# A change to a kernel

A Trainium2 kernel in raw Bass. Each change is traced through the code before it is run; then its result is given, and at the end why.

## The inputs

The reference program's inputs, by name, type and shape:

~~~text
x: float32 [32, 256, 256]
ctx_1024: float32 [32, 256, 256]
L0_xattn_Wq: float32 [256, 256]
L0_xattn_Wk: float32 [256, 256]
L0_xattn_Wv: float32 [256, 256]
L1_xattn_norm1_w: float32 [256]
L1_xattn_norm1_b: float32 [256]
L1_xattn_norm2_w: float32 [256]
L1_xattn_norm2_b: float32 [256]
L1_xattn_norm3_w: float32 [256]
L1_xattn_norm3_b: float32 [256]
L1_xattn_gamma1: float32 [256]
L1_xattn_gamma2: float32 [256]
L1_xattn_fc1_w: float32 [4, 256]
L1_xattn_fc1_b: float32 [4]
L1_xattn_fc2_w: float32 [256, 4]
L1_xattn_fc2_b: float32 [256]
~~~

## The kernel

This version passes the check below. Parts that the changes do not touch are left out, as marked.

~~~python
from contextlib import ExitStack
import concourse.bass as bass
from concourse import mybir
F32 = mybir.dt.float32
BF16 = mybir.dt.bfloat16
I32 = mybir.dt.int32
ALU = mybir.AluOpType
ACT = mybir.ActivationFunctionType
AX = mybir.AxisListType
P = 128
B = 32
N = 256
D = 256
NT = N // P
DC = D // P
TILES = B * NT
NH = 16
DK = D // NH
H = 4
U = H + 2
EPS = 1e-5
VW = 32
SCALE1 = float(D) ** -0.5
RSQRT_SEED = float(0x5F3759DF)
NEWTON = 3
NCHAIN = 9 + 3 * NEWTON
SLOTS_L = ((0, 1, 3), (3, 1, 2), (5, 1, 1))
SLOTS_R = ((0, 3, 2), (1, 3, 2), (2, 1, 1))
QUADS = B // 4
SLOT = 64
SU = 6 * U
CO = 2 * H + 2
SC = 6 * CO
HP = [(8 * o + 2 * i + e, 8 * o + 2 * i + e + 2) for o in range(2) for e in range(2) for i in (0, 2)]
NHP = len(HP)
COLS = {}
# ... lines 37 to 41 left out
NPAR = _n
def build(nc, x, ctx, x0t, c0t, wqt, wkt, wvt, params, out):
    stack = ExitStack()
    def sb(name, shape, dt=F32):
        return stack.enter_context(nc.sbuf_tensor(name, shape, dt))
    def sem(name):
        return stack.enter_context(nc.semaphore(name))
    psum = stack.enter_context(nc.psum_tensor("psum", [P, 8 * 512], F32))
    bank = [psum[:, 512 * i:512 * (i + 1)] for i in range(8)]
    def tiles(ap, w=256):
        return ap[:, 0:2 * w].rearrange("p (a b) -> p a b", a=2)
    par = sb("par", [P, NPAR])
    ident = sb("ident", [P, P])
    identb = sb("identb", [P, P], BF16)
    sel = sb("sel", [2 * VW, NT * P], BF16)
    meanw = sb("meanw", [P, P])
    scalew = sb("scalew", [P, P])
# ... lines 59 to 61 left out
    kTm = sb("kTm", [P, 2, 2, N])
    v1 = sb("v1", [P, NT, NH, VW])
    hmax = sb("hmax", [P, 4, NT])
    hsum = sb("hsum", [P, NT, NH])
# ... lines 66 to 74 left out
    XT, FT = sb("XT", [P, 2, DC, N]), sb("FT", [P, 2, DC, N])
    Fall = sb("Fall", [P, B * DC * N])
    nmax = sb("nmax", [P, 2, NT])
    E = sb("E", [P, 2, NT * N])
    PT = sb("PT", [P, 2, NT * N])
    V1 = sb("V1", [P, 4, NT, H + 1])
    OA = sb("OA", [P, QUADS, NT, 4, H + 1])
    a5c = sb("a5c", [P, DC, H + 1])
    MT = sb("MT", [P, DC, U])
    prodQ = sb("prodQ", [P, DC, (H + 1) ** 2])
    prodK = sb("prodK", [P, DC, U * U])
    Q = sb("Q", [P, (H + 1) ** 2])
    K = sb("K", [P, U * U])
# ... lines 88 to 100 left out
    cutR = wkT[:, :, :].rearrange("p c d -> p (c d)")[:, 0:TILES * U].rearrange("p (t k) -> p t k", k=U)
    sU = sb("sU", [P, 2, TILES, SLOT], BF16)
    sC = sb("sC", [P, TILES, SLOT], BF16)
    co = sb("co", [P, TILES, CO])
    Rt = sb("Rt", [P, DC, CO])
    Rcut = sb("Rcut", [P, DC, CO])
    stR = sb("stR", [P, DC, 2, SLOT], BF16)
    RT = sb("RT", [P, DC * P], BF16)
    sT = sb("sT", [P, 2, 2 * NT * P], BF16)
    nm2 = sb("nm2", [P, 2, 2, VW], BF16)
    nm2T = sb("nm2T", [2 * VW, 2, P], BF16)
    PT2 = sb("PT2", [P, 4, 2, NT * N])
    big = PT2[:, :, :, :].rearrange("p a m n -> p (a m n)")
    o2T = wqT
    OB = sb("OB", [P, TILES, U])
    rB = sb("rB", [P, TILES])
    cT = sb("cT", [P, 2, NT * P], BF16)
    fin = sb("fin", [P, 4, DC * N])
    oT = fin[:, 0:2, :]
    def c_(name, i=None, w=None):
        a, b = COLS[name]
        return par[:, a:b] if i is None else par[:, a + i:a + i + 1]
    par_in, q_in, k_in, v_in = sem("par_in"), sem("q_in"), sem("k_in"), sem("v_in")
    consts = sem("consts")
    q_mm, k_mm, v_mm = sem("q_mm"), sem("k_mm"), sem("v_mm")
    qT_ok, kT_ok, v1_ok = sem("qT_ok"), sem("kT_ok"), sem("v1_ok")
    s0_mm, max0_ok, exp0_ok = sem("s0_mm"), sem("max0_ok"), sem("exp0_ok")
    p0_mm, o0_mm = sem("p0_mm"), sem("o0_mm")
    oT_ok = [sem("oT_first"), sem("oT_second")]
    ot_mm = sem("ot_mm")
    pt0_ok = [sem("pt0_even"), sem("pt0_odd")]
    hsum_ok, tgt2_ok = sem("hsum_ok"), sem("tgt2_ok")
    c_in = [sem(f"c_in{j}") for j in range(4)]
    x_in = [sem(f"x_in{j}") for j in range(4)]
    y_ok, bn_ok = sem("y_ok"), sem("bn_ok")
    stat_ok, z_ok = sem("stat_ok"), sem("z_ok")
    xt_mm, yt_mm, XT_ok, FT_ok = sem("xt_mm"), sem("yt_mm"), sem("XT_ok"), sem("FT_ok")
    f_saved = [sem(f"f_saved{j}") for j in range(2)]
    s_mm, v_mm1, max_ok, exp_ok = sem("s_mm"), sem("v_mm1"), sem("max_ok"), sem("exp_ok")
    V1_ok, p_mm, PT_ok, o_mm, o_saved = sem("V1_ok"), sem("p_mm"), sem("PT_ok"), sem("o_mm"), sem("o_saved")
    alg = sem("alg")
    mean_mm, qk_mm, gelu_ok = sem("mean_mm"), sem("qk_mm"), sem("gelu_ok")
    r_mm, rt_ok, zero_ok = sem("r_mm"), sem("rt_ok"), sem("zero_ok")
    st_mm, sT_ok, right_ok = sem("st_mm"), sem("sT_ok"), sem("right_ok")
    s2_mm, max2_ok, m_mm, m_ok, s2m_mm = sem("s2_mm"), sem("max2_ok"), sem("m_mm"), sem("m_ok"), sem("s2m_mm")
    exp2_ok, o2_mm, o2_saved = sem("exp2_ok"), sem("o2_mm"), sem("o2_saved")
    o2T_ok, back_mm = sem("o2T_ok"), sem("back_mm")
    ct_mm, cT_ok, f_mm, fin_ok = sem("ct_mm"), sem("cT_ok"), sem("f_mm"), sem("fin_ok")
    out_done = [sem(f"out_done{j}") for j in range(4)]
    x_d = x.rearrange("b (p t) d -> b p (t d)", t=NT)
    c_d = ctx.rearrange("b (p t) d -> b p (t d)", t=NT)
    out_d = out.rearrange("b p c n -> b p (c n)")
    def phase(eng, step, first, last, g0, g1):
        for i in range(first, 4 * g0):
            step(i, i % 4, i // 4)
        with eng.Fori(g0, g1) as g:
            for j in range(4):
                step(g * 4 + j, j, g)
        for i in range(4 * g1, last):
            step(i, i % 4, i // 4)
    PAIRS = B // 2
    def live(i, k):
        return not isinstance(i, int) or 0 <= i + k < B
    def later(i, k):
        return not isinstance(i, int) or i + k >= 0
    ALG = {}
    def slots(to, w, place):
        a, step, n = place
        return to[:, :, 0:6 * w].rearrange("p t (s k) -> p t s k", k=w)[:, :, a:a + step * (n - 1) + 1:step, :]
    def repeated(v, n):
        return v.unsqueeze(2).to_broadcast([P, v.shape[1], n, v.shape[2]])
    def EH(n):
        return E[:, n, :] if n < 2 else PT2[:, 0, n - 2, :]
    SBANK = ((bank[3], bank[4]), (bank[2], bank[7]))
    def couple(v, q, t, half):
        first = 8 * q + 4 * t + 2 * half
        return v[:, first:first + 2, :].rearrange("p m r -> p (m r)")
    block = stack.enter_context(nc.Block())
    @block.sync
    def _(sp):
        sp.dma_start(par[:, :], params).then_inc(par_in, 16)
        for dst, src, arrived in ((x0T, x0t, q_in), (wqT, wqt, q_in), (c0T, c0t, k_in), (wkT, wkt, k_in),
                                  (wvT, wvt, v_in)):
            sp.dma_start(dst[:, :, :], src).then_inc(arrived, 16)
        def step(i, j, g):
            if live(i, 6):
                slot = (j + 6) % 4
                if later(i, 2):
                    sp.wait_ge(z_ok, 4 * (i + 3))
                sp.dma_start(cN[:, slot, :], c_d[i + 6, :, :]).then_inc(c_in[slot], 16)
                sp.dma_start(xN[:, slot, :], x_d[i + 6, :, :]).then_inc(x_in[slot], 16)
            if live(i, 1):
                sp.wait_ge(FT_ok, 2 * (i + 2))
                sp.dma_start(Fall[:, bass.ds((i + 1) * (DC * N), DC * N)],
                             FT[:, (j + 1) % 2, :, :].rearrange("p c n -> p (c n)"))\
                    .then_inc(f_saved[(j + 1) % 2], 16)
        phase(sp, step, -6, B, 1, 6)
        for s in f_saved:
            sp.wait_ge(s, 16 * (B // 2))
        for b in range(B):
            sp.wait_ge(fin_ok, b + 1)
            sp.dma_start(out_d[b, :, :], fin[:, b % 4, :]).then_inc(out_done[b % 4], 16)
        for s in out_done:
            sp.wait_ge(s, 16 * (B // 4))
    @block.vector
    def _(dve):
        count = [0]
        def link(ins, name=None):
            ins.then_inc(alg, 1)
            count[0] += 1
            dve.wait_ge(alg, count[0])
            if name:
                ALG[name] = count[0]
        def left_cuts(v, left, to, w):
            link(dve.tensor_copy(slots(to, w, SLOTS_L[0]), repeated(v, 3)))
            link(dve.tensor_tensor(left, v, to[:, :, 0:w], ALU.subtract))
            link(dve.tensor_copy(slots(to, w, SLOTS_L[1]), repeated(left, 2)))
            link(dve.tensor_tensor(to[:, :, 5 * w:6 * w], left, to[:, :, 3 * w:4 * w], ALU.subtract))
        def right_cuts(v, left, to, w):
            link(dve.tensor_copy(slots(to, w, SLOTS_R[0]), repeated(v, 2)))
            link(dve.tensor_copy(to[:, :, 5 * w:6 * w], v))
            link(dve.tensor_tensor(left, v, to[:, :, 0:w], ALU.subtract))
            link(dve.tensor_copy(slots(to, w, SLOTS_R[1]), repeated(left, 2)))
            link(dve.tensor_tensor(to[:, :, 2 * w:3 * w], left, to[:, :, w:2 * w], ALU.subtract))
# ... lines 225 to 242 left out
        for e, m in enumerate(("even", "odd")):
            dve.tensor_scalar(kTm[:, e, :, :], tiles(bank[1]), c_(m), None, ALU.mult).then_inc(kT_ok, 1)
        dve.wait_ge(qk_mm, 1)
        link(dve.tensor_copy(Q[:, :], bank[7][:, 0:(H + 1) ** 2]))
        link(dve.tensor_copy(K[:, :], bank[7][:, 64:64 + U * U]), "QK")
        for p in range(NHP + 1):
            if p < NHP:
# ... lines 250 to 252 left out
                for m in range(2):
                    dve.tensor_reduce(hmax[:, 2 * (p % 2) + m, :], tiles(SBANK[p % 2][m]), AX.X, ALU.max, negate=True)\
                        .then_inc(max0_ok, 1)
            if p >= 1:
# ... lines 257 to 260 left out
        dve.wait_ge(o0_mm, NHP)
        dve.tensor_copy(oT[:, 1, :], bank[1][:, :]).then_inc(oT_ok[1], 1)
        dve.wait_ge(ot_mm, 1)
        for t in range(NT):
# ... lines 265 to 271 left out
        def rsqrt(v, y, t, chain):
            chain(dve.tensor_scalar(y.bitcast(I32), v.bitcast(I32), 1, None, ALU.logical_shift_right))
            chain(dve.tensor_scalar(y.bitcast(I32), y.bitcast(I32), -1.0, RSQRT_SEED, ALU.mult, ALU.add))
            for _ in range(NEWTON):
                chain(dve.tensor_tensor(t, y, y, ALU.mult))
                chain(dve.scalar_tensor_tensor(t, t, -0.5, v, ALU.mult, ALU.mult))
                chain(dve.scalar_tensor_tensor(y, t, 1.5, y, ALU.add, ALU.mult))
        def output_operand(part):
            if part == 0:
                link(dve.tensor_tensor(g12[:, :], c_("g1"), c_("g2"), ALU.mult))
                for c in range(DC):
                    link(dve.tensor_scalar(Rt[:, c, 0:H], a5[:, c, 0:H], c_("g2", c), None, ALU.mult))
                    link(dve.tensor_scalar(Rt[:, c, H:CO], MT[:, c, :], g12[:, c:c + 1], None, ALU.mult))
                    link(dve.scalar_tensor_tensor(Rt[:, c, CO - 1:CO], a5[:, c, H:H + 1], c_("g2", c),
                                                  Rt[:, c, CO - 1:CO], ALU.mult, ALU.add))
                dve.wait_ge(zero_ok, 4)
            else:
                left_cuts(Rt[:, :, :], Rcut[:, :, :], stR[:, :, part - 1, :], CO)
                ALG["stR"] = count[0]
        def step(i, j, g):
            if isinstance(i, int) and 1 <= i <= 3:
                output_operand(i - 1)
            if live(i, 4):
# ... lines 295 to 300 left out
                if m == 1:
                    done = [(2 * g + (j + 4) // 2) * NCHAIN]
                    def inc(ins):
                        ins.then_inc(stat_ok, 1)
                        done[0] = done[0] + 1
                    def chain(ins):
                        inc(ins)
                        dve.wait_ge(stat_ok, done[0])
# ... lines 309 to 313 left out
                    inc(dve.tensor_tensor(apart, half[:, :, 1:2], half[:, :, 4:5], ALU.subtract))
                    inc(dve.tensor_tensor(total, half[:, :, 1:2], half[:, :, 4:5], ALU.add))
                    chain(dve.tensor_tensor(squares, half[:, :, 2:3], half[:, :, 5:6], ALU.add))
                    inc(dve.tensor_scalar(nmean[:, pr, :], mv[:, 0, :], -0.5, None, ALU.mult))
                    chain(dve.tensor_tensor(apart, apart, apart, ALU.mult))
                    chain(dve.scalar_tensor_tensor(vps[:, pr, :], mv[:, 1, :], D / 4.0, mv[:, 2, :], ALU.mult, ALU.add))
                    chain(dve.tensor_scalar(vps[:, pr, :], vps[:, pr, :], 1.0 / D, EPS, ALU.mult, ALU.add))
                    rsqrt(vps[:, pr, :], rstd[:, pr, :], nwt[:, pr, :], chain)
            if live(i, 0):
                dve.wait_ge(s_mm, i + 1)
                if later(i, -2):
                    dve.wait_ge(exp_ok, 2 * i - 2)
                dve.tensor_reduce(nmax[:, j % 2, :], tiles(bank[2 + j % 2]), AX.X, ALU.max, negate=True)\
                    .then_inc(max_ok, 1)
                dve.wait_ge(v_mm1, i + 1)
# ... lines 329 to 339 left out
        def spread(ap, w):
            return ap.unsqueeze(2).to_broadcast([P, TILES, w])
        def quadratic(dst, v, m, n):
            w = big[:, 0:TILES * n * n].rearrange("p (t j i) -> p t j i", t=TILES, j=n)
            link(dve.tensor_tensor(w, v.unsqueeze(2).to_broadcast([P, TILES, n, n]),
                                   m.rearrange("p (j i) -> p j i", j=n).unsqueeze(1).to_broadcast([P, TILES, n, n]),
                                   ALU.mult))
            link(dve.tensor_reduce(dst, w, AX.X, ALU.add))
        dve.wait_ge(o_saved, B)
        oa = OA[:, :, :, :, :].rearrange("p q t i k -> p (q t i) k")
        ut = u[:, :, :]
        link(dve.reciprocal(rA[:, :].unsqueeze(2), oa[:, :, H:H + 1]))
        link(dve.tensor_tensor(hpre[:, :, :], oa[:, :, 0:H], spread(rA[:, :], H), ALU.mult))
        link(dve.tensor_tensor(hpre[:, :, :], hpre[:, :, :], c_("fc1b").unsqueeze(1).to_broadcast([P, TILES, H]),
                               ALU.add), "hpre")
        dve.wait_ge(gelu_ok, 1)
        quadratic(W5[:, :, :], ha[:, :, :], Q[:, :], H + 1)
        link(dve.tensor_tensor(W5[:, :, :], W5[:, :, :], ha[:, :, :], ALU.mult))
        link(dve.tensor_reduce(var[:, :], W5[:, :, :], AX.X, ALU.add))
        link(dve.tensor_scalar(var[:, :], var[:, :], EPS, None, ALU.add))
        rsqrt(var[:, :], r3[:, :], t3[:, :], link)
        link(dve.tensor_tensor(ut[:, :, 0:H + 1], ha[:, :, :], spread(r3[:, :], H + 1), ALU.mult), "u")
        quadratic(uK[:, :, :], ut, K[:, :], U)
        dve.wait_ge(zero_ok, 8)
        left_cuts(uK[:, :, :], cut[:, :, 0:U], sU[:, 0, :, :], U)
        ALG["left"] = count[0]
        def maxima(p):
            r = p % 2
            dve.wait_ge(s2_mm, p + 1)
            if p >= 2:
                dve.wait_ge(m_mm, p - 1)
            dve.tensor_reduce(nm2[:, r, :, 0:NT], psum[:, 1024 * r:1024 * (r + 1)].rearrange("p (m t k) -> p m t k", m=2, t=NT),
                              AX.X, ALU.max, negate=True).then_inc(max2_ok, 1)
        def collected(q):
            dve.wait_ge(o2_mm, q + 1)
            if q >= 2:
                dve.wait_ge(back_mm, q - 1)
            dve.tensor_copy(o2T[:, q % 2, :], bank[6][:, 0:N]).then_inc(o2T_ok, 1)
        def returned(q):
            dve.wait_ge(back_mm, q + 1)
            dve.tensor_copy(OB[:, 8 * q:8 * (q + 1), :],
                            bank[7][:, 0:NT * P].rearrange("p (t k) -> p t k", k=VW)[:, :, 0:U]).then_inc(o2_saved, 1)
        for p in range(PAIRS):
            maxima(p)
            if p % 2 == 1 and p >= 3:
                collected((p - 3) // 2)
            if p % 2 == 0 and p >= 4:
                returned((p - 4) // 2)
        collected(QUADS - 1)
        returned(QUADS - 2)
        returned(QUADS - 1)
        dve.wait_ge(o2_saved, QUADS)
        ob = OB[:, :, :]
        link(dve.reciprocal(rB[:, :].unsqueeze(2), ob[:, :, U - 1:U]))
        link(dve.tensor_tensor(co[:, :, H:CO - 1], ob[:, :, 0:H + 1], spread(rB[:, :], H + 1), ALU.mult))
        link(dve.tensor_copy(co[:, :, 0:H], ha[:, :, 0:H]))
        right_cuts(co[:, :, :], cut[:, :, :], sC[:, :, :], CO)
        ALG["sC"] = count[0]
        for b in range(B):
            dve.wait_ge(f_mm, b + 1)
            if b >= 4:
                dve.wait_ge(out_done[b % 4], 16 * (b // 4))
            dve.tensor_tensor(fin[:, b % 4, :], bank[b % 4], Fall[:, b * (DC * N):(b + 1) * (DC * N)], ALU.add)\
                .then_inc(fin_ok, 1)
    @block.gpsimd
    def _(pool):
        pool.memset(ident[:, :], 0.0).then_inc(consts, 1)
        pool.memset(identb[:, :], 0.0).then_inc(consts, 1)
        pool.memset(sel[:, :], 0.0).then_inc(consts, 1)
        pool.wait_ge(consts, 3)
        pool.affine_select(out=ident[:, :], in_=ident[:, :], compare_op=ALU.not_equal, fill=1.0, base=0,
                           pattern=[[-1, P]], channel_multiplier=1).then_inc(consts, 1)
        pool.affine_select(out=identb[:, :], in_=identb[:, :], compare_op=ALU.not_equal, fill=1.0, base=0,
                           pattern=[[-1, P]], channel_multiplier=1).then_inc(consts, 1)
        for m in range(2):
            if m == 1:
                pool.wait_ge(consts, 6)
            pool.affine_select(out=sel[:, :], in_=sel[:, :], compare_op=ALU.not_equal, fill=1.0, base=-VW * m,
                               pattern=[[-1, NT], [0, P]], channel_multiplier=1).then_inc(consts, 1)
        pool.memset(meanw[:, :], 1.0 / D).then_inc(consts, 1)
        pool.memset(scalew[:, :], SCALE1).then_inc(consts, 1)
        pool.memset(v1[:, :, :, DK:DK + 1], 1.0).then_inc(consts, 1)
        pool.memset(V1[:, :, :, H:H + 1], 1.0).then_inc(consts, 1)
        pool.memset(v1[:, :, :, DK + 1:VW], 0.0).then_inc(consts, 1)
        pool.memset(ha[:, :, H:H + 1], 1.0).then_inc(zero_ok, 1)
        pool.memset(u[:, :, U - 1:U], 1.0).then_inc(zero_ok, 1)
        pool.memset(co[:, :, CO - 1:CO], 1.0).then_inc(zero_ok, 1)
        pool.memset(stR[:, :, :, :], 0.0).then_inc(zero_ok, 1)
        pool.memset(nm2[:, :, :, :], 0.0).then_inc(zero_ok, 1)
        for side in range(2):
            pool.memset(sU[:, side, :, SU:SLOT], 0.0).then_inc(zero_ok, 1)
        pool.memset(sC[:, :, SC:SLOT], 0.0).then_inc(zero_ok, 1)
        def step(i, j, g):
# ... lines 433 to 437 left out
            if live(i, 5):
                slot = (j + 5) % 4
                use = g * 4 + j + 5 - slot
                if isinstance(i, int) and i + 5 == 0:
                    pool.wait_ge(tgt2_ok, NT)
                pool.wait_ge(x_in[slot], use * 4 + 16)
                pool.tensor_tensor(xN[:, slot, :], xN[:, slot, :], tgt2[:, :, :].rearrange("p t d -> p (t d)"),
                                   ALU.add).then_inc(y_ok, 1)
            if live(i, 3):
                for t in range(2 * NT):
# ... lines 448 to 450 left out
                    pool.tensor_scalar(dst[:, zslot, cols], src[:, zslot, cols], nmean[:, pair, k:k + 1],
                                       rstd[:, pair, k:k + 1], ALU.add, ALU.mult).then_inc(z_ok, 1)
        phase(pool, step, -5, B, 1, 6)
        pool.wait_ge(alg, ALG["u"])
        pool.wait_ge(zero_ok, 8)
        to = sU[:, 1, :, :]
        def rlink(ins):
            ins.then_inc(right_ok, 1)
        rlink(pool.tensor_copy(slots(to, U, SLOTS_R[0]), repeated(u[:, :, :], 2)))
        rlink(pool.tensor_copy(to[:, :, 5 * U:6 * U], u[:, :, :]))
        pool.wait_ge(right_ok, 2)
        rlink(pool.tensor_tensor(cutR[:, :, :], u[:, :, :], to[:, :, 0:U], ALU.subtract))
        pool.wait_ge(right_ok, 3)
        rlink(pool.tensor_copy(slots(to, U, SLOTS_R[1]), repeated(cutR[:, :, :], 2)))
        pool.wait_ge(right_ok, 4)
        rlink(pool.tensor_tensor(to[:, :, 2 * U:3 * U], cutR[:, :, :], to[:, :, U:2 * U], ALU.subtract))
    @block.scalar
    def _(act):
        act.wait_ge(q_mm, 1)
        act.activation(qT[:, :, :], tiles(bank[0]), ACT.Copy, scale=float(DK) ** -0.5).then_inc(qT_ok, 1)
        act.wait_ge(v_mm, 1)
        act.wait_ge(consts, 10)
        for t in range(NT):
            act.activation(v1[:, t, :, 0:DK], bank[2][:, t * D:(t + 1) * D].rearrange("p (h k) -> p h k", h=NH),
                           ACT.Copy).then_inc(v1_ok, 1)
        for p in range(NHP + 1):
            if p == 6:
                act.wait_ge(o0_mm, NHP // 2)
                act.activation(oT[:, 0, :], bank[0][:, :], ACT.Copy).then_inc(oT_ok[0], 1)
            if p < NHP:
                for m in range(2):
# ... lines 482 to 485 left out
                    for t in range(NT):
                        act.activation(EH(n)[:, t * N:(t + 1) * N], SBANK[p % 2][m][:, t * N:(t + 1) * N], ACT.Exp,
                                       bias=hmax[:, n, t:t + 1]).then_inc(exp0_ok, 1)
            if p >= 1:
                act.wait_ge(p0_mm, 2 * p - 1)
                if p >= 2:
                    act.wait_ge(o0_mm, p - 1)
                act.activation(PT[:, 0, :], bank[5][:, :], ACT.Copy).then_inc(pt0_ok[0], 1)
        def step(i, j, g):
            n = (j + 1) % 2
            if live(i, 1):
                act.wait_ge(yt_mm, i + 2)
                if later(i, -1):
                    act.wait_ge(s_mm, i)
                    act.wait_ge(f_saved[n], (g * 4 + j + 1 - n) * 8)
                for c in range(DC):
                    act.activation(FT[:, n, c, :], bank[1][:, c * N:(c + 1) * N], ACT.Identity,
# ... lines 503 to 508 left out
            if live(i, 0):
# ... lines 510 to 512 left out
                for t in range(NT):
                    act.activation(E[:, j % 2, t * N:(t + 1) * N], bank[2 + j % 2][:, t * N:(t + 1) * N], ACT.Exp,
                                   bias=nmax[:, j % 2, t:t + 1]).then_inc(exp_ok, 1)
            if live(i, -1):
                act.wait_ge(p_mm, i)
                if later(i, -3):
                    act.wait_ge(o_mm, i - 2)
                act.activation(PT[:, n, :], bank[4 + n][:, :], ACT.Copy).then_inc(PT_ok, 1)
        phase(act, step, -1, B + 1, 1, 7)
        act.wait_ge(r_mm, 1)
        act.activation(RT[:, :], bank[5][:, 0:DC * P // 2].bitcast(BF16), ACT.Copy).then_inc(rt_ok, 1)
        act.wait_ge(alg, ALG["hpre"])
        act.activation(ha[:, :, 0:H], hpre[:, :, :], ACT.Gelu).then_inc(gelu_ok, 1)
        def turned(p):
            act.wait_ge(st_mm, p + 1)
            if p >= 2:
                act.wait_ge(s2_mm, p - 1)
            act.activation(sT[:, p % 2, :], bank[4][:, 0:NT * P].bitcast(BF16), ACT.Copy).then_inc(sT_ok, 1)
        def maxima_turned(p):
            act.wait_ge(m_mm, p + 1)
            if p >= 2:
                act.wait_ge(s2m_mm, p - 1)
            act.activation(nm2T[:, p % 2, :], bank[5][0:2 * VW, 0:P // 2].bitcast(BF16), ACT.Copy).then_inc(m_ok, 1)
        def weights(p):
            act.wait_ge(s2m_mm, p + 1)
            if p >= 4:
                act.wait_ge(o2_mm, p // 2 - 1)
            act.activation(PT2[:, p % 4, :, :].rearrange("p m n -> p (m n)"),
                           psum[:, 1024 * (p % 2):1024 * (p % 2 + 1)], ACT.Exp).then_inc(exp2_ok, 1)
        turned(0)
        turned(1)
        for p in range(PAIRS):
            maxima_turned(p)
            if p + 2 < PAIRS:
                turned(p + 2)
            weights(p)
        for p in range(PAIRS):
            act.wait_ge(ct_mm, p + 1)
            if p >= 2:
                act.wait_ge(f_mm, 2 * p - 2)
            act.activation(cT[:, p % 2, :], bank[4 + p % 2][:, 0:NT * P // 2].bitcast(BF16), ACT.Copy).then_inc(cT_ok, 1)
    @block.tensor
    def _(pe):
        pe.wait_ge(par_in, 16)
        pe.wait_ge(consts, 9)
        a5 = c_("a5").rearrange("p (c k) -> p c k", c=DC)
        for c in range(DC):
            last = pe.matmul(bank[6][:, 0:H + 1], meanw[:, :], a5[:, c, :], start=c == 0, stop=c == DC - 1)
        last.then_inc(mean_mm, 1)
        for arrived, n, w, src, b, done in ((q_in, 32, wqT, x0T, 0, q_mm), (k_in, 32, wkT, c0T, 1, k_mm)):
            pe.wait_ge(arrived, n)
            for o in range(2):
                for c in range(DC):
                    last = pe.matmul(bank[b][:, o * N:(o + 1) * N], w[:, c, o * P:(o + 1) * P], src[:, c, :],
# ... lines 567 to 583 left out
        for p in range(NHP + 2):
            if p < NHP:
                if p >= 2:
                    pe.wait_ge(exp0_ok, 4 * (p - 1))
                for t in range(NT):
                    for m, h in enumerate(HP[p]):
                        o, q, e = h // 8, 32 * ((h % 8) // 2), h % 2
                        last = pe.matmul(SBANK[p % 2][m][:, t * N:(t + 1) * N], qT[q:q + 32, o, t * P:(t + 1) * P],
                                         kTm[q:q + 32, e, o, :], start=True, stop=True)
                last.then_inc(s0_mm, 1)
            if 1 <= p <= NHP:
# ... lines 595 to 597 left out
                for m in range(2):
                    pe.wait_ge(exp0_ok, 4 * (p - 1) + 2 * (m + 1))
                    n = 2 * ((p - 1) % 2) + m
                    for k in range(NT):
                        for t in range(NT):
                            last = pe.transpose(bank[5 + m][:, k * N + t * P:k * N + (t + 1) * P],
                                                EH(n)[:, t * N + k * P:t * N + (k + 1) * P], ident[:, :])
                    last.then_inc(p0_mm, 1)
            if p >= 2:
# ... lines 607 to 610 left out
                for k in range(NT):
                    for m, h in enumerate(HP[p - 2]):
                        four, row = h // 4, VW * (h % 4)
                        last = pe.matmul(bank[four // 2][row:row + VW, (four % 2) * N:(four % 2 + 1) * N],
                                         v1[:, k, h, :], PT[:, m, k * N:(k + 1) * N],
                                         start=k == 0, stop=k == NT - 1, skip_group_check=True)
                last.then_inc(o0_mm, 1)
        for group in range(NH // 4):
            pe.wait_ge(oT_ok[group // 2], 1)
            for t in range(NT):
                last = pe.transpose(bank[5 + t][:, group * P:(group + 1) * P],
                                    oT[:, group // 2, (group % 2) * N + t * P:(group % 2) * N + (t + 1) * P], ident[:, :])
        last.then_inc(ot_mm, 1)
        fc1 = fc1s
        def step(i, j, g):
            n = (j + 1) % 2
            if live(i, 1):
# ... lines 628 to 631 left out
                for b, z, done in ((0, zc, xt_mm), (1, zy, yt_mm)):
                    for c in range(DC):
                        for t in range(NT):
                            last = pe.transpose(bank[b][:, c * N + t * P:c * N + (t + 1) * P],
                                                z[:, (j + 1) % 4, t * D + c * P:t * D + (c + 1) * P], ident[:, :])
                    last.then_inc(done, 1)
            if live(i, 0):
# ... lines 639 to 654 left out
            if live(i, -1):
# ... lines 656 to 658 left out
                for k in range(NT):
                    for t in range(NT):
                        last = pe.transpose(bank[4 + n][:, k * N + t * P:k * N + (t + 1) * P],
                                            E[:, n, t * N + k * P:t * N + (k + 1) * P], ident[:, :])
                last.then_inc(p_mm, 1)
            if live(i, -2):
# ... lines 665 to 669 left out
                    pe.wait_ge(alg, ALG["QK"])
                for t in range(NT):
                    for k in range(NT):
                        last = pe.matmul(bank[7][:, t * (H + 1):(t + 1) * (H + 1)],
                                         PT[:, j % 2, k * N + t * P:k * N + (t + 1) * P], V1[:, (j + 2) % 4, k, :],
                                         start=k == 0, stop=k == NT - 1)
                last.then_inc(o_mm, 1)
        phase(pe, step, -1, B + 2, 1, 7)
        pe.wait_ge(PT_ok, B)
        pe.wait_ge(alg, ALG["stR"])
        for c in range(DC):
            last = pe.transpose(bank[5][:, c * P // 2:(c + 1) * P // 2].bitcast(BF16),
                                stR[:, c, :, :].rearrange("p m r -> p (m r)"), identb[:, :])
        last.then_inc(r_mm, 1)
        pe.wait_ge(rt_ok, 1)
        def turn(p):
            if p >= 1:
                pe.wait_ge(sT_ok, p)
            for side in range(2):
                for t in range(NT):
                    k = (side * NT + t) * P // 2
                    last = pe.transpose(bank[4][:, k:k + P // 2].bitcast(BF16), couple(sU[:, side, :, :], p // 2, t, p % 2),
                                        identb[:, :])
            last.then_inc(st_mm, 1)
        def scores(p):
            pe.wait_ge(sT_ok, p + 1)
            if p >= 2:
                pe.wait_ge(exp2_ok, p - 1)
            for k in range(NT):
                for m in range(2):
                    rows = slice(SLOT * m, SLOT * m + SU)
                    last = pe.matmul(bank[2 * (p % 2) + m][:, k * N:(k + 1) * N],
                                     sT[rows, p % 2, k * P:(k + 1) * P], sT[rows, p % 2, NT * P:2 * NT * P],
                                     start=k == 0, stop=True, skip_group_check=True)
            last.then_inc(s2_mm, 1)
        def maxima_turn(p):
            pe.wait_ge(max2_ok, p + 1)
            if p >= 1:
                pe.wait_ge(m_ok, p)
            pe.transpose(bank[5][0:2 * VW, 0:P // 2].bitcast(BF16), nm2[:, p % 2, :, :].rearrange("p m r -> p (m r)"),
                         identb[:, :]).then_inc(m_mm, 1)
        def shift(p):
            pe.wait_ge(m_ok, p + 1)
            for t in range(NT):
                for m in range(2):
                    rows = slice(VW * m, VW * m + NT)
                    last = pe.matmul(tiles(bank[2 * (p % 2) + m])[:, :, t * P:(t + 1) * P],
                                     sel[rows, t * P:(t + 1) * P],
                                     nm2T[rows, p % 2, :].unsqueeze(1).to_broadcast([NT, NT, P]), start=False, stop=True,
                                     skip_group_check=True)
            last.then_inc(s2m_mm, 1)
        def attend(q):
            pe.wait_ge(exp2_ok, 2 * q + 2)
            if q >= 1:
                pe.wait_ge(o2T_ok, q)
            for k in range(NT):
                for i in range(4):
                    last = pe.matmul(bank[6][VW * i:VW * i + U, 0:N], u[:, 8 * q + 4 * k + i, :],
                                     PT2[:, (2 * q + i // 2) % 4, i % 2, k * N:(k + 1) * N], start=k == 0, stop=k == NT - 1,
                                     skip_group_check=True)
            last.then_inc(o2_mm, 1)
        def back(q):
            pe.wait_ge(o2T_ok, q + 1)
            if q >= 1:
                pe.wait_ge(o2_saved, q)
            for t in range(NT):
                last = pe.transpose(bank[7][:, t * P:(t + 1) * P], o2T[:, q % 2, t * P:(t + 1) * P], ident[:, :])
            last.then_inc(back_mm, 1)
        pe.wait_ge(alg, ALG["left"])
        pe.wait_ge(right_ok, 5)
        pe.wait_ge(zero_ok, 8)
        turn(0)
        scores(0)
        turn(1)
        scores(1)
        for p in range(PAIRS):
            maxima_turn(p)
            if p % 2 == 0 and p >= 2:
                attend(p // 2 - 1)
            if p + 2 < PAIRS:
                turn(p + 2)
            shift(p)
            if p % 2 == 1 and p >= 3:
                back((p - 3) // 2)
            if p + 2 < PAIRS:
                scores(p + 2)
        attend(QUADS - 1)
        back(QUADS - 1)
        def turn3(p):
            if p >= 2:
                pe.wait_ge(cT_ok, p - 1)
            for t in range(NT):
                last = pe.transpose(bank[4 + p % 2][:, t * P // 2:(t + 1) * P // 2].bitcast(BF16),
                                    couple(sC, p // 2, t, p % 2), identb[:, :])
            last.then_inc(ct_mm, 1)
        pe.wait_ge(alg, ALG["sC"])
        turn3(0)
        for p in range(PAIRS):
            if p + 1 < PAIRS:
                turn3(p + 1)
            pe.wait_ge(cT_ok, p + 1)
            for m in range(2):
                rows = slice(SLOT * m, SLOT * m + SC)
                if p >= 2:
                    pe.wait_ge(fin_ok, p * 2 + m - 3)
                for c in range(DC):
                    last = pe.matmul(bank[2 * (p % 2) + m][:, c * N:(c + 1) * N], RT[rows, c * P:(c + 1) * P],
                                     cT[rows, p % 2, :], start=True, stop=True)
                last.then_inc(f_mm, 1)
    stack.close()
def kernel(**inputs):
# ... lines 781 to 784 left out
    def columns(v):
        return v.reshape(DC, P, -1).transpose(1, 0, 2).reshape(P, -1)
    def by_feature(m):
        return m.T.reshape(DC, P, -1).transpose(1, 0, 2)
    def tokens(m):
        return m.reshape(P, NT, D).transpose(1, 0, 2).reshape(N, D)
    even = (np.arange(P) // DK % 2 == 0).astype(np.float32)
    pieces = {
# ... lines 793 to 809 left out
    args = [nc.dram_tensor(k, v.shape, mybir.dt.from_np(v.dtype), kind="ExternalInput").ap() for k, v in arrays.items()]
    args.append(nc.dram_tensor("out", (B, P, DC, N), F32, kind="ExternalOutput").ap())
    build(nc, *args)
    got = run_bass_kernel_spmd(nc, [arrays], core_ids=[0]).results[0]["out"]
    return got.reshape(B, P, DC, NT, P).transpose(0, 4, 3, 2, 1).reshape(B, N, D)
~~~

## The check

Each version is built for the chip and then run in the instruction-level simulator with its race detector on. The run must end, and the outputs must be finite and agree with the reference within bounds. A version can fail by a data race, a semaphore race, a deadlock, NaN or inf, wrong values, a read of memory that it has not written, or a refusal by the build. The simulator fills memory that was never written with NaN and refuses most reads of bytes that still belong to an earlier tile. The race detector takes semaphore waits and drains, with what follows from them, as order. Queue order serves between TensorE's matmuls and transposes, except in the row-tile case below; on another engine it does not order a compute instruction's write after an earlier compute instruction's read, whatever the distance. It also counts as data races, when nothing orders them, two engines on one PSUM bank and 32-partition quadrant, reads included; two matmuls from different row tiles of one tiling mode into one bank and quadrant; and two Pool instructions in which different Q7 cores both read or both write the same 16 partitions, the cores being counted from each operand's start partition. A wait on an engine's compute instruction covers its earlier compute instructions. Most reads of SBUF or PSUM bytes last written under another tensor's name are refused, padding included.

## Change 1, to the kernel above

~~~diff
--- before.py
+++ after.py
@@ -115,8 +115,7 @@
     OB = sb("OB", [P, TILES, U])
     rB = sb("rB", [P, TILES])
     cT = sb("cT", [P, 2, NT * P], BF16)
-    fin = sb("fin", [P, 4, DC * N])
-    oT = fin[:, 0:2, :]
+    oT = sb("oT", [P, 2, DC * N])
     def c_(name, i=None, w=None):
         a, b = COLS[name]
         return par[:, a:b] if i is None else par[:, a + i:a + i + 1]
@@ -141,12 +140,13 @@
     alg = sem("alg")
     mean_mm, qk_mm, gelu_ok = sem("mean_mm"), sem("qk_mm"), sem("gelu_ok")
     r_mm, rt_ok, zero_ok = sem("r_mm"), sem("rt_ok"), sem("zero_ok")
-    st_mm, sT_ok, right_ok = sem("st_mm"), sem("sT_ok"), sem("right_ok")
+    st_mm, right_ok = sem("st_mm"), sem("right_ok")
+    sT_ok = [sem("sT_even"), sem("sT_odd")]
     s2_mm, max2_ok, m_mm, m_ok, s2m_mm = sem("s2_mm"), sem("max2_ok"), sem("m_mm"), sem("m_ok"), sem("s2m_mm")
     exp2_ok, o2_mm, o2_saved = sem("exp2_ok"), sem("o2_mm"), sem("o2_saved")
     o2T_ok, back_mm = sem("o2T_ok"), sem("back_mm")
     ct_mm, cT_ok, f_mm, fin_ok = sem("ct_mm"), sem("cT_ok"), sem("f_mm"), sem("fin_ok")
-    out_done = [sem(f"out_done{j}") for j in range(4)]
+    out_done = sem("out_done")
     x_d = x.rearrange("b (p t) d -> b p (t d)", t=NT)
     c_d = ctx.rearrange("b (p t) d -> b p (t d)", t=NT)
     out_d = out.rearrange("b p c n -> b p (c n)")
@@ -172,6 +172,8 @@
     def EH(n):
         return E[:, n, :] if n < 2 else PT2[:, 0, n - 2, :]
     SBANK = ((bank[3], bank[4]), (bank[2], bank[7]))
+    def scored(p):
+        return psum[:, 1024 * (p % 3):1024 * (p % 3 + 1)]
     def couple(v, q, t, half):
         first = 8 * q + 4 * t + 2 * half
         return v[:, first:first + 2, :].rearrange("p m r -> p (m r)")
@@ -199,9 +201,8 @@
             sp.wait_ge(s, 16 * (B // 2))
         for b in range(B):
             sp.wait_ge(fin_ok, b + 1)
-            sp.dma_start(out_d[b, :, :], fin[:, b % 4, :]).then_inc(out_done[b % 4], 16)
-        for s in out_done:
-            sp.wait_ge(s, 16 * (B // 4))
+            sp.dma_start(out_d[b, :, :], Fall[:, b * (DC * N):(b + 1) * (DC * N)]).then_inc(out_done, 16)
+        sp.wait_ge(out_done, 16 * B)
     @block.vector
     def _(dve):
         count = [0]
@@ -364,29 +365,37 @@
         left_cuts(uK[:, :, :], cut[:, :, 0:U], sU[:, 0, :, :], U)
         ALG["left"] = count[0]
         def maxima(p):
-            r = p % 2
             dve.wait_ge(s2_mm, p + 1)
             if p >= 2:
                 dve.wait_ge(m_mm, p - 1)
-            dve.tensor_reduce(nm2[:, r, :, 0:NT], psum[:, 1024 * r:1024 * (r + 1)].rearrange("p (m t k) -> p m t k", m=2, t=NT),
-                              AX.X, ALU.max, negate=True).then_inc(max2_ok, 1)
+            dve.tensor_reduce(nm2[:, p % 2, :, 0:NT], scored(p).rearrange("p (m t k) -> p m t k", m=2, t=NT), AX.X,
+                              ALU.max, negate=True).then_inc(max2_ok, 1)
+        def turned(p):
+            dve.wait_ge(st_mm, p + 1)
+            if p >= 2:
+                dve.wait_ge(s2_mm, p - 1)
+            dve.tensor_copy(sT[:, 1, :], bank[6][:, 0:NT * P].bitcast(BF16)).then_inc(sT_ok[1], 1)
         def collected(q):
             dve.wait_ge(o2_mm, q + 1)
             if q >= 2:
                 dve.wait_ge(back_mm, q - 1)
-            dve.tensor_copy(o2T[:, q % 2, :], bank[6][:, 0:N]).then_inc(o2T_ok, 1)
+            dve.tensor_copy(o2T[:, q % 2, :], bank[7][:, 0:N]).then_inc(o2T_ok, 1)
         def returned(q):
             dve.wait_ge(back_mm, q + 1)
             dve.tensor_copy(OB[:, 8 * q:8 * (q + 1), :],
-                            bank[7][:, 0:NT * P].rearrange("p (t k) -> p t k", k=VW)[:, :, 0:U]).then_inc(o2_saved, 1)
-        for p in range(PAIRS):
-            maxima(p)
+                            bank[7][:, N:N + NT * P].rearrange("p (t k) -> p t k", k=VW)[:, :, 0:U]).then_inc(o2_saved, 1)
+        for p in range(PAIRS + 1):
+            if p < PAIRS:
+                maxima(p)
+            if p == 0:
+                turned(1)
+            elif p % 2 == 1 and p + 2 < PAIRS:
+                turned(p + 2)
             if p % 2 == 1 and p >= 3:
                 collected((p - 3) // 2)
             if p % 2 == 0 and p >= 4:
                 returned((p - 4) // 2)
         collected(QUADS - 1)
-        returned(QUADS - 2)
         returned(QUADS - 1)
         dve.wait_ge(o2_saved, QUADS)
         ob = OB[:, :, :]
@@ -395,12 +404,12 @@
         link(dve.tensor_copy(co[:, :, 0:H], ha[:, :, 0:H]))
         right_cuts(co[:, :, :], cut[:, :, :], sC[:, :, :], CO)
         ALG["sC"] = count[0]
+        for s in f_saved:
+            dve.wait_ge(s, 16 * (B // 2))
         for b in range(B):
+            own = Fall[:, b * (DC * N):(b + 1) * (DC * N)]
             dve.wait_ge(f_mm, b + 1)
-            if b >= 4:
-                dve.wait_ge(out_done[b % 4], 16 * (b // 4))
-            dve.tensor_tensor(fin[:, b % 4, :], bank[b % 4], Fall[:, b * (DC * N):(b + 1) * (DC * N)], ALU.add)\
-                .then_inc(fin_ok, 1)
+            dve.tensor_tensor(own, bank[b % 4], own, ALU.add).then_inc(fin_ok, 1)
     @block.gpsimd
     def _(pool):
         pool.memset(ident[:, :], 0.0).then_inc(consts, 1)
@@ -527,24 +536,26 @@
             act.wait_ge(st_mm, p + 1)
             if p >= 2:
                 act.wait_ge(s2_mm, p - 1)
-            act.activation(sT[:, p % 2, :], bank[4][:, 0:NT * P].bitcast(BF16), ACT.Copy).then_inc(sT_ok, 1)
+            act.activation(sT[:, 0, :], bank[6][:, 0:NT * P].bitcast(BF16), ACT.Copy).then_inc(sT_ok[0], 1)
         def maxima_turned(p):
             act.wait_ge(m_mm, p + 1)
             if p >= 2:
                 act.wait_ge(s2m_mm, p - 1)
-            act.activation(nm2T[:, p % 2, :], bank[5][0:2 * VW, 0:P // 2].bitcast(BF16), ACT.Copy).then_inc(m_ok, 1)
+            act.activation(nm2T[:, p % 2, :], bank[6][0:2 * VW, NT * P:NT * P + P // 2].bitcast(BF16), ACT.Copy).then_inc(m_ok, 1)
         def weights(p):
             act.wait_ge(s2m_mm, p + 1)
             if p >= 4:
                 act.wait_ge(o2_mm, p // 2 - 1)
             act.activation(PT2[:, p % 4, :, :].rearrange("p m n -> p (m n)"),
-                           psum[:, 1024 * (p % 2):1024 * (p % 2 + 1)], ACT.Exp).then_inc(exp2_ok, 1)
+                           scored(p), ACT.Exp).then_inc(exp2_ok, 1)
         turned(0)
-        turned(1)
+        turned(2)
+        maxima_turned(0)
         for p in range(PAIRS):
-            maxima_turned(p)
-            if p + 2 < PAIRS:
-                turned(p + 2)
+            if p + 1 < PAIRS:
+                maxima_turned(p + 1)
+            if p % 2 == 1 and p + 3 < PAIRS:
+                turned(p + 3)
             weights(p)
         for p in range(PAIRS):
             act.wait_ge(ct_mm, p + 1)
@@ -684,21 +695,21 @@
         pe.wait_ge(rt_ok, 1)
         def turn(p):
             if p >= 1:
-                pe.wait_ge(sT_ok, p)
+                pe.wait_ge(sT_ok[(p - 1) % 2], (p + 1) // 2)
             for side in range(2):
                 for t in range(NT):
                     k = (side * NT + t) * P // 2
-                    last = pe.transpose(bank[4][:, k:k + P // 2].bitcast(BF16), couple(sU[:, side, :, :], p // 2, t, p % 2),
+                    last = pe.transpose(bank[6][:, k:k + P // 2].bitcast(BF16), couple(sU[:, side, :, :], p // 2, t, p % 2),
                                         identb[:, :])
             last.then_inc(st_mm, 1)
         def scores(p):
-            pe.wait_ge(sT_ok, p + 1)
-            if p >= 2:
-                pe.wait_ge(exp2_ok, p - 1)
+            pe.wait_ge(sT_ok[p % 2], p // 2 + 1)
+            if p >= 3:
+                pe.wait_ge(exp2_ok, p - 2)
             for k in range(NT):
                 for m in range(2):
                     rows = slice(SLOT * m, SLOT * m + SU)
-                    last = pe.matmul(bank[2 * (p % 2) + m][:, k * N:(k + 1) * N],
+                    last = pe.matmul(bank[2 * (p % 3) + m][:, k * N:(k + 1) * N],
                                      sT[rows, p % 2, k * P:(k + 1) * P], sT[rows, p % 2, NT * P:2 * NT * P],
                                      start=k == 0, stop=True, skip_group_check=True)
             last.then_inc(s2_mm, 1)
@@ -706,14 +717,14 @@
             pe.wait_ge(max2_ok, p + 1)
             if p >= 1:
                 pe.wait_ge(m_ok, p)
-            pe.transpose(bank[5][0:2 * VW, 0:P // 2].bitcast(BF16), nm2[:, p % 2, :, :].rearrange("p m r -> p (m r)"),
+            pe.transpose(bank[6][0:2 * VW, NT * P:NT * P + P // 2].bitcast(BF16), nm2[:, p % 2, :, :].rearrange("p m r -> p (m r)"),
                          identb[:, :]).then_inc(m_mm, 1)
         def shift(p):
             pe.wait_ge(m_ok, p + 1)
             for t in range(NT):
                 for m in range(2):
                     rows = slice(VW * m, VW * m + NT)
-                    last = pe.matmul(tiles(bank[2 * (p % 2) + m])[:, :, t * P:(t + 1) * P],
+                    last = pe.matmul(tiles(bank[2 * (p % 3) + m])[:, :, t * P:(t + 1) * P],
                                      sel[rows, t * P:(t + 1) * P],
                                      nm2T[rows, p % 2, :].unsqueeze(1).to_broadcast([NT, NT, P]), start=False, stop=True,
                                      skip_group_check=True)
@@ -724,7 +735,7 @@
                 pe.wait_ge(o2T_ok, q)
             for k in range(NT):
                 for i in range(4):
-                    last = pe.matmul(bank[6][VW * i:VW * i + U, 0:N], u[:, 8 * q + 4 * k + i, :],
+                    last = pe.matmul(bank[7][VW * i:VW * i + U, 0:N], u[:, 8 * q + 4 * k + i, :],
                                      PT2[:, (2 * q + i // 2) % 4, i % 2, k * N:(k + 1) * N], start=k == 0, stop=k == NT - 1,
                                      skip_group_check=True)
             last.then_inc(o2_mm, 1)
@@ -733,7 +744,7 @@
             if q >= 1:
                 pe.wait_ge(o2_saved, q)
             for t in range(NT):
-                last = pe.transpose(bank[7][:, t * P:(t + 1) * P], o2T[:, q % 2, t * P:(t + 1) * P], ident[:, :])
+                last = pe.transpose(bank[7][:, N + t * P:N + (t + 1) * P], o2T[:, q % 2, t * P:(t + 1) * P], ident[:, :])
             last.then_inc(back_mm, 1)
         pe.wait_ge(alg, ALG["left"])
         pe.wait_ge(right_ok, 5)
@@ -742,18 +753,22 @@
         scores(0)
         turn(1)
         scores(1)
-        for p in range(PAIRS):
-            maxima_turn(p)
+        turn(2)
+        maxima_turn(0)
+        shift(0)
+        for p in range(PAIRS + 1):
+            if p + 1 < PAIRS:
+                maxima_turn(p + 1)
+            if p + 3 < PAIRS:
+                turn(p + 3)
             if p % 2 == 0 and p >= 2:
                 attend(p // 2 - 1)
-            if p + 2 < PAIRS:
-                turn(p + 2)
-            shift(p)
             if p % 2 == 1 and p >= 3:
                 back((p - 3) // 2)
             if p + 2 < PAIRS:
                 scores(p + 2)
-        attend(QUADS - 1)
+            if p + 1 < PAIRS:
+                shift(p + 1)
         back(QUADS - 1)
         def turn3(p):
             if p >= 2:
~~~

### Trace

1. The hunks, in order.
- `fin` is removed; `oT` becomes its own tensor [P, 2, 512].
- `sT_ok` becomes two semaphores by parity; `out_done` becomes one.
- `scored(p)` rotates the scores over banks 0-1, 2-3, 4-5 by `p % 3`.
- SP stores from `Fall` and waits once for `16 * B`.
- DVE: `maxima` reads `scored(p)`; a new `turned` copies bank 6 columns 0:256 into `sT[:, 1]`; `collected` reads bank 7 columns 0:256, `returned` bank 7 columns 256:512; new loop order; the final add is in place on `Fall` after waits on `f_saved`.
- ACT: `turned` handles even p from bank 6 columns 0:256; `maxima_turned` reads bank 6 columns 256:320, partitions 0:64; new order.
- PE: `turn` and `maxima_turn` both write bank 6; `attend` and `back` both write bank 7; `scores` waits on `exp2_ok >= p - 2`; new order.

2. Orders per engine, with PAIRS = 16 and QUADS = 8.
- PE: turn0, scores0, turn1, scores1, turn2, maxima_turn0, shift0; p=0: maxima_turn1, turn3, scores2, shift1; p=1: maxima_turn2, turn4, scores3, shift2; p=2: maxima_turn3, turn5, attend0, scores4, shift3; p=3: maxima_turn4, turn6, back0, scores5, shift4.
- ACT: turned0, turned2, maxima_turned0; maxima_turned1, weights0; maxima_turned2, turned4, weights1; maxima_turned3, weights2.
- DVE: maxima0, turned1; maxima1, turned3; maxima2; maxima3, turned5, collected0; maxima4, returned0.

3. Does the start block? turn0 gives `st_mm` = 1. ACT turned0 gives `sT_ok[0]` = 1, and scores0 gives `s2_mm` = 1. turn1 waits on `sT_ok[0] >= 1`, which is met. DVE maxima0 runs, then turned1 (`st_mm >= 2`) gives `sT_ok[1]` = 1. scores1 and turn2 each need `sT_ok[1] >= 1`. ACT turned2 needs `st_mm >= 3` and `s2_mm >= 1`. maxima_turn0 needs `max2_ok >= 1`, given by maxima0. Every wait is met, so the run reaches maxima_turn0.

4. Bank 6 at the start. The Trainium skill, page "PSUM — Partial Sum Buffer", states that two engines on one bank and quadrant collide even at disjoint columns, and the check counts that as a data race. The accesses in order:
- turn0 (PE write), then ACT turned0, ordered by `st_mm >= 1`.
- turn1 after that read, by `pe.wait_ge(sT_ok[(p - 1) % 2], (p + 1) // 2)` = `sT_ok[0] >= 1`.
- DVE turned1 after turn1 by `st_mm >= 2`, and so after ACT's read too.
- turn2 after DVE's read by `sT_ok[1] >= 1`.
Up to here each access follows the one before by a wait.

5. Is maxima_turn0 ordered against ACT turned2? ACT runs `act.activation(sT[:, 0, :], bank[6][:, 0:NT * P].bitcast(BF16), ACT.Copy)` on all 128 partitions once `st_mm >= 3`, and raises `sT_ok[0]` to 2. PE's next instruction after turn2 is `pe.transpose(bank[6][0:2 * VW, NT * P:NT * P + P // 2]...)`, writing partitions 0:64, quadrants 0 and 1 of bank 6. Its waits are `pe.wait_ge(max2_ok, p + 1)` = 1, and none on `m_ok` since p = 0. `max2_ok` = 1 comes from DVE maxima0, which waited only on `s2_mm >= 1`, long before turn2. PE first waits for `sT_ok[0] >= 2` in turn3, later in its stream. In the other direction, turned2 waits on `st_mm` and `s2_mm`, not on `m_mm`. Neither access is ordered before the other: an ACT read and a PE write meet on bank 6, quadrants 0 and 1. In the passing version these were banks 4 and 5.

6. Does the pattern recur? In trip p=0, turn3 waits on `sT_ok[0] >= 2` only. It follows maxima_turn1, whose result ACT maxima_turned1 reads from bank 6 after `m_mm >= 2`. turn3 has no wait on `m_ok >= 2`; that comes at shift1. That is a second unordered pair. DVE turned3 (`st_mm >= 4`, `s2_mm >= 2`) also reads bank 6 with no order against ACT maxima_turned1, a read against a read, which the check counts. For a middle trip, p=7, turn10 waits on `sT_ok[1] >= 5` and again not on `m_ok >= 9`. The last such pair is turn15 at p=12 against maxima_turned13.

7. Later waits, for a deadlock. p=0: maxima_turn1 needs `max2_ok >= 2` and `m_ok >= 1`, both reachable. scores2 needs `sT_ok[0] >= 2`. p=1: maxima_turn2 needs maxima2, which sits behind turned3 on DVE, and turn3 was issued at p=0. turn4 needs `sT_ok[1] >= 2` from turned3. scores3 needs `exp2_ok >= 1` from weights0, which needs shift0. shift2 needs maxima_turned2, behind weights0. p=2: attend0 needs `exp2_ok >= 2`; weights1 is behind turned4 (`st_mm >= 5`, `s2_mm >= 3`), both given at p=0 and p=1. scores5 at p=3 needs turned5, which needs turn5 and `s2_mm >= 4`. At the end, attend7 at p=16 needs `exp2_ok >= 16` and `o2T_ok >= 7` (collected6 at DVE p=15, after attend6 at PE p=14). back6 at p=15 needs `o2_saved >= 6` (returned5 at DVE p=14). back7 needs collected7 and returned6. The counts add up: 8 per `sT_ok`, 8 `o2_saved`. No cycle shows.

8. Score banks. scores(p) reuses the banks of p-3 and waits on `exp2_ok >= p - 2`, which is weights(p-3). That follows shift(p-3), which follows maxima(p-3) through `m_ok`, `m_mm` and `max2_ok`. First use of banks 4 and 5 is scores2: `pe.wait_ge(PT_ok, B)` and `pe.wait_ge(rt_ok, 1)` cover ACT's earlier reads. The rotation is sound.

9. Bank 7. attend1 (PE p=4) waits on `o2T_ok >= 1` and `exp2_ok >= 4`. DVE returned0 reads columns 256:512 after `back_mm >= 1`. PE's maxima_turn5 at p=4 waits on `max2_ok >= 6`, DVE maxima5, which is issued after returned0 (DVE p=4), and a wait on a compute instruction covers that engine's earlier compute instructions. So attend1 follows returned0. back(q) waits on `o2T_ok >= q + 1` and `o2_saved >= q`. attend7 at p=16 has no maxima_turn in front: its last DVE cover is `o2T_ok >= 7`, collected6, while returned6 comes after it on DVE and waits only on `back_mm >= 7`. That is a further unordered pair on bank 7, late in the run.

10. The tail. DVE waits on both `f_saved` for 256 before touching `Fall`; each store waits on `fin_ok >= b + 1` and reads its own slice. `out_done` has a single wait at the full 512, which only all increments meet. `oT` is written under its own name before the transposes read it. SBUF shrinks by 4 KiB per partition. The lines of `kernel` and `step` that are left out are not touched by the diff.

11. Weighing. No deadlock or build refusal shows in the printed lines. The first fault is the pair in step 5, maxima_turn0 against ACT turned2 on bank 6, unordered on every schedule because no semaphore links them. The pairs of steps 6 and 9 come after it. The forecast is a data race by PSUM bank conflict.

Verdict before the run: it fails with a data race (chance of passing: 3 in 100).

### Result

The version failed with a data race.

~~~text
PsumBankConflict: PSUM bank conflict (core 0): Activation READ(psum) and the earlier PE WRITE(psum) both use PSUM bank 6, partitions 0-31, and nothing orders them: the earlier instruction is PE instruction #945 and engine Activation is only synchronized with PE instructions through #944.
Prior Instruction I-2578 :  PE Matmult wait:S[max2_ok]>=1 out=[dt.bfloat16@psum_set+6656:[[8192, 64], [1, 128]]] in=[dt.bfloat16@identb_set:[[128, 128], [1, 128]], dt.bfloat16@nm2_set:[[128, 128], [1, 64]]] start_tensor_calc=True stop_tensor_calc=True is_transpose=True tile_size=(128, 64) tile_position=(0, 0)  update:S[m_mm]++1
Current Instruction I-1693 : ACT Activation wait:S[s2_mm]>=1 out=[dt.bfloat16@sT_set:[[1024, 128], [1, 512]]] in=[dt.bfloat16@psum_set+6144:[[8192, 128], [1, 512]], 0, 1, 0] func=ActivationFunctionType.Copy  update:S[sT_even]++1
~~~

## Trying a fix

Step 5 found it: PE's earlier write with `update:S[m_mm]++1` is `maxima_turn(0)`, and the Activation read on `S[s2_mm]>=1` is `turned(2)`, bank 6. Steps 6 and 9 name its siblings. PE must wait for each bank's last reader before writing again.

~~~diff
--- before.py
+++ after.py
@@ -697,4 +697,6 @@
             if p >= 1:
                 pe.wait_ge(sT_ok[(p - 1) % 2], (p + 1) // 2)
+            if p >= 3:
+                pe.wait_ge(m_ok, p - 1)
             for side in range(2):
                 for t in range(NT):
@@ -715,4 +717,6 @@
             last.then_inc(s2_mm, 1)
         def maxima_turn(p):
+            done = min(max(p + 1, 2), PAIRS - 1)
+            pe.wait_ge(sT_ok[done % 2], done // 2 + 1)
             pe.wait_ge(max2_ok, p + 1)
             if p >= 1:
@@ -733,5 +737,5 @@
             pe.wait_ge(exp2_ok, 2 * q + 2)
             if q >= 1:
-                pe.wait_ge(o2T_ok, q)
+                pe.wait_ge(o2_saved, q)
             for k in range(NT):
                 for i in range(4):
~~~

Each PE write to bank 6 now follows the last read, so ACT and DVE reads alternate through PE too. `turn(2)` precedes `maxima_turn(0)` and gets no `m_ok` wait. In `attend`, `o2_saved >= q` also implies `collected(q - 1)`. The new risk is deadlock: `turned(p + 1)`, `maxima_turned(p - 2)` and `returned(q - 1)` need only PE work issued before the waits. Left-out users of banks 6 and 7 remain a smaller risk. Chance of passing: 88 in 100.

The patched version passed the check.

The run confirms that the three edits together clear the reported pair and end without deadlock; no edit was tested alone, and the patched version was not run on a chip. The patch cures the fault: it keeps the results packed in banks 6 and 7 and orders the accesses to them. "Steps 6 and 9 name its siblings" is incomplete: `maxima_turn(3)` against ACT `turned(4)` was also unordered, and the new wait in `maxima_turn` covers it.

## Why change 1 failed

The deciding rule, from the check and the Trainium skill, page "PSUM — Partial Sum Buffer", is that two engines on one bank and quadrant need an order whatever the columns. Before the change, separate banks meant that `sT_ok` and `m_ok` each guarded one bank alone. By that page a chip raises `PSUM_COLLISION` and can return wrong data on overlap, possible here since both become ready after `turn(2)` (not run).

The trace in hindsight. Step 5 decided it: it named the pair in the message and the missing wait.

The result confirms step 3, that the run reaches `maxima_turn(0)`. It leaves step 7's absence of deadlock, the first use of banks 4 and 5 by `scores` in step 8 and the output adds and stores of step 10 not run for this version. The pairs of steps 6 and 9 follow from the printed waits, but their failure was not run; the patched version adds a wait for each.

Step 6 is incomplete. From `maxima_turn(3)` against `turned(4)` on, the pair of step 5 recurs at odd p up to 13: `m_ok >= p` reaches `maxima_turned(p - 1)`, which ACT issues before `turned(p + 1)`.

Steps 4, 8 and 9 did not trace readers of banks 4 to 7 in left-out lines of earlier phases; the verdict did not rest on them.

To carry over. When a change packs two PSUM results into different columns of one bank, list every access to that bank and quadrant by any engine, and find an order, from waits or drains, between every two of them by different engines, reads against reads included, in the prologue, the middle trips and the last trip.
